# A change to a kernel

A Trainium2 kernel in raw Bass. Each change is traced through the code before it is run; then its result is given, and at the end why.

## The inputs

From the reference program:

~~~python
kernel_name = 'mk_dlrm_tower_d1_rec_r8_6a1820'
~~~

The reference program's inputs, by name, type and shape:

~~~text
dense_ctx: float32 [512, 16]
ids: int32 [512, 32]
tbl_0: float32 [125000, 32]
tbl_1: float32 [12500, 32]
tbl_2: float32 [125000, 32]
tbl_3: float32 [12500, 32]
tbl_4: float32 [125000, 32]
tbl_5: float32 [1000, 32]
tbl_6: float32 [1000, 32]
tbl_7: float32 [12500, 32]
tbl_8: float32 [1250, 32]
tbl_9: float32 [125000, 32]
tbl_10: float32 [1250, 32]
tbl_11: float32 [1250, 32]
tbl_12: float32 [1250, 32]
tbl_13: float32 [1000, 32]
tbl_14: float32 [125000, 32]
tbl_15: float32 [1250, 32]
tbl_16: float32 [125000, 32]
tbl_17: float32 [125000, 32]
tbl_18: float32 [1250, 32]
tbl_19: float32 [12500, 32]
tbl_20: float32 [1000, 32]
tbl_21: float32 [1250, 32]
tbl_22: float32 [1250, 32]
tbl_23: float32 [12500, 32]
tbl_24: float32 [12500, 32]
tbl_25: float32 [1250, 32]
tbl_26: float32 [1000, 32]
tbl_27: float32 [1000, 32]
tbl_28: float32 [12500, 32]
tbl_29: float32 [1000, 32]
tbl_30: float32 [1250, 32]
tbl_31: float32 [1000, 32]
W_top1: float32 [272, 512]
b_top1: float32 [512]
W_top2: float32 [512, 256]
b_top2: float32 [256]
W_top3: float32 [256, 1]
L0_rec_filter_0: float32 [1, 1024, 128]
L0_rec_filter_1: float32 [1, 4096, 128]
~~~

## The kernel

This version passes the check below.

~~~python
from contextlib import ExitStack
import concourse.bass as bass
from concourse import mybir
FIELDS, DIM, BATCH = 32, 32, 512
MAPS = 128
QUARTERS = 128 // FIELDS
ROWS = BATCH // QUARTERS
TILES = 4
CHUNKS = ROWS // TILES
COLS = TILES * 128
RUN = TILES * DIM
SHIFTS = 4
GROUPS = 4
BANK = 512
HEADS = BANK // MAPS
BANKS = FIELDS // HEADS
HALF = BANKS // 2
FEEDS = HALF * HEADS
DRING, ARING = 4, 2
CTX, TOP1, TOP2 = 16, 512, 256
T1, T2 = TOP1 // 128, TOP2 // 128
LEAD = 3
def dlrm_tower(nc, table, ids, offsets, dense, w0a, w0b, w0c, w1, wt1, bt1, wt2, bt2, wt3, select, out):
    fp32, f32r, i32 = mybir.dt.float32, mybir.dt.float32r, mybir.dt.int32
    ALU = mybir.AluOpType
    ACT = mybir.ActivationFunctionType
    AX = mybir.AxisListType
    with ExitStack() as ctx:
        def sb(name, shape, dt=fp32):
            return ctx.enter_context(nc.sbuf_tensor(name, shape, dt))
        def sem(name):
            return ctx.enter_context(nc.semaphore(name))
        x_rows = nc.dram_tensor("x_rows", (2, FIELDS + FIELDS // 2, COLS), fp32, kind="Internal").ap()
        raw_ids = sb("raw_ids", [128, ROWS], i32)
        offset = sb("offset", [128, 1], i32)
        all_ids = sb("all_ids", [128, ROWS], i32)
        row_ids = [sb(f"row_ids{p}", [128, TILES], i32) for p in range(2)]
        emb = [sb(f"emb{p}", [128, RUN]) for p in range(2)]
        weigh = [sb(f"weigh{p}", [128, TILES, FIELDS]) for p in range(2)]
        x_same = [sb(f"x_same{p}", [128, COLS]) for p in range(2)]
        x_shift = [sb(f"x_shift{p}", [128, GROUPS, COLS]) for p in range(2)]
        x_last = [sb(f"x_last{p}", [FIELDS, COLS]) for p in range(2)]
        z = [sb(f"z{p}", [128, GROUPS, COLS]) for p in range(2)]
        z_last = [sb(f"z_last{p}", [FIELDS, COLS]) for p in range(2)]
        v = sb("v", [128, GROUPS, MAPS])
        v_b = sb("v_b", [128, GROUPS, MAPS])
        v_last = sb("v_last", [FIELDS, MAPS])
        cur1 = [sb(f"cur1_{p}", [128, COLS]) for p in range(2)]
        cur_hi = [sb(f"cur_hi{p}", [128, COLS], f32r) for p in range(2)]
        cur_lo = [sb(f"cur_lo{p}", [128, COLS], f32r) for p in range(2)]
        w_raw = sb("w_raw", [128, FIELDS * MAPS])
        w_hi = sb("w_hi", [128, FIELDS * MAPS], f32r)
        w_lo = sb("w_lo", [128, FIELDS * MAPS], f32r)
        part = [sb(f"part{p}", [128, TILES, 2, MAPS]) for p in range(2)]
        prod = [sb(f"prod{p}", [128, FEEDS, MAPS]) for p in range(2)]
        side = [sb(f"side{p}", [128, TILES, MAPS]) for p in range(2)]
        both = sb("both", [128, TILES, MAPS])
        whole = sb("whole", [128, TILES, MAPS])
        cur2 = [sb(f"cur2_{p}", [128, TILES, MAPS]) for p in range(2)]
        sel = sb("sel", [128, QUARTERS])
        pool1 = sb("pool1", [128, BATCH])
        pool2 = sb("pool2", [128, BATCH])
        ctx_sb = sb("ctx_sb", [CTX, BATCH])
        wt1_sb = sb("wt1_sb", [128, 2, TOP1])
        wt1_ctx = sb("wt1_ctx", [CTX, TOP1])
        bt1_sb = sb("bt1_sb", [128, T1])
        wt2_sb = sb("wt2_sb", [128, T1, TOP2])
        bt2_sb = sb("bt2_sb", [128, T2])
        wt3_sb = sb("wt3_sb", [128, T2])
        h1 = sb("h1", [128, T1, BATCH])
        h2 = sb("h2", [128, T2, BATCH])
        y_sb = sb("y_sb", [1, BATCH])
        def ps(name):
            return ctx.enter_context(nc.psum_tensor(name, [128, BANK], fp32))
        t_dve = [ps(f"t_dve{r}") for r in range(DRING)]
        t_act = [ps(f"t_act{r}") for r in range(ARING)]
        acc1 = ps("acc1")
        acc_pool2 = ps("acc_pool2")
        ids_loaded, v_loaded, w_loaded, top_loaded = (
            sem("ids_loaded"), sem("v_loaded"), sem("w_loaded"), sem("top_loaded"))
        gathered = [sem(f"gathered{p}") for p in range(2)]
        rows_written = [sem(f"rows_written{p}") for p in range(2)]
        x_loaded = [sem(f"x_loaded{p}") for p in range(2)]
        out_written = sem("out_written")
        ids_ready = sem("ids_ready")
        row_ids_ready = sem("row_ids_ready")
        v_ready, wh_ready, wl_ready = sem("v_ready"), sem("wh_ready"), sem("wl_ready")
        weigh_ready = sem("weigh_ready")
        z_ready = sem("z_ready")
        layer1_done = sem("layer1_done")
        hi_ready, cur1_ready = sem("hi_ready"), sem("cur1_ready")
        lo_ready = sem("lo_ready")
        pool1_ready = sem("pool1_ready")
        dve_bank, act_bank = sem("dve_bank"), sem("act_bank")
        added = sem("added")
        weighed = sem("weighed")
        folded = sem("folded")
        side_ready = sem("side_ready")
        summed = sem("summed")
        cur2_ready = sem("cur2_ready")
        pool2_done = sem("pool2_done")
        pool2_ready = sem("pool2_ready")
        top1_done, top2_done, top3_done = sem("top1_done"), sem("top2_done"), sem("top3_done")
        h1_ready, h2_ready, y_ready = sem("h1_ready"), sem("h2_ready"), sem("y_ready")
        block = ctx.enter_context(nc.Block())
        def wait(eng, s, value):
            if not (isinstance(value, int) and value <= 0):
                eng.wait_ge(s, value)
        def over_chunks(eng, chunk, head=2, tail=2):
            for c in range(head):
                chunk(c, c % 2)
            with eng.Fori(head // 2, (CHUNKS - tail) // 2) as pair:
                for parity in range(2):
                    chunk(pair * 2 + parity, parity)
            for c in range(CHUNKS - tail, CHUNKS):
                chunk(c, c % 2)
        def before(c, parity):
            return (c - parity) // 2
        LOADS = 2 + GROUPS
        @block.sync
        def _(sp):
            sp.dma_start(raw_ids[:, :], ids).then_inc(ids_loaded, 16)
            sp.dma_start(offset[:, :], offsets).then_inc(ids_loaded, 16)
            def chunk(c, p):
                turn = before(c, p) + 1
                wait(sp, layer1_done, c - 1)
                sp.wait_ge(gathered[p], turn * (16 * TILES))
                rows = x_rows[p].rearrange("h (q c) -> q h c", q=QUARTERS)
                for q in range(QUARTERS):
                    sp.dma_start(rows[q, 0:FIELDS], emb[p][q * FIELDS:(q + 1) * FIELDS, :]).then_inc(rows_written[p], 16)
                for q in range(QUARTERS):
                    sp.dma_start(rows[q, FIELDS:FIELDS + FIELDS // 2],
                                 emb[p][q * FIELDS:q * FIELDS + FIELDS // 2, :]).then_inc(rows_written[p], 16)
                sp.wait_ge(rows_written[p], turn * (16 * 2 * QUARTERS))
                src = x_rows[p]
                first, stride = src.offset, COLS
                sp.dma_start(x_same[p][:, :],
                             bass.AP(src.tensor, first, [[0, SHIFTS], [stride, FIELDS], [1, COLS]])).then_inc(x_loaded[p], 16)
                for g in range(GROUPS):
                    sp.dma_start(x_shift[p][:, g, :],
                                 bass.AP(src.tensor, first + g * SHIFTS * stride,
                                         [[stride, SHIFTS], [stride, FIELDS], [1, COLS]])).then_inc(x_loaded[p], 16)
                sp.dma_start(x_last[p][:, :], src[FIELDS // 2:FIELDS + FIELDS // 2, :]).then_inc(x_loaded[p], 16)
            over_chunks(sp, chunk)
            sp.wait_ge(y_ready, 1)
            sp.dma_start(out, y_sb[:, :]).then_inc(out_written, 16)
            sp.wait_ge(out_written, 16)
        @block.gpsimd
        def _(pool):
            def stage(c, p):
                wait(pool, rows_written[p], before(c, p) * (16 * 2 * QUARTERS))
                wait(pool, weigh_ready, c - 1)
                nc.gpsimd.tensor_copy(row_ids[p][:, :], all_ids[:, bass.ds(c * TILES, TILES)]).then_inc(row_ids_ready, 1)
            def gather(p):
                for i in range(TILES):
                    nc.gpsimd.indirect_dma_start(
                        emb[p][:, i * DIM:(i + 1) * DIM], None, table,
                        bass.IndirectOffsetOnAxis(ap=row_ids[p][:, i:i + 1], axis=0)).then_inc(gathered[p], 16)
            def fold(c, i, p, staged=None):
                src = prod[i % 2]
                tile = c * TILES + i
                pool.wait_ge(weighed, (tile + 1) * HALF)
                left, step = FEEDS // 2, 0
                while left > 1:
                    nc.gpsimd.tensor_tensor(src[:, 0:left, :], src[:, 0:left, :], src[:, left:2 * left, :],
                                            ALU.add).then_inc(folded, 1)
                    step += 1
                    pool.wait_ge(folded, tile * 3 + step)
                    left //= 2
                if i == 0:
                    wait(pool, summed, (c - 1) * 2)
                if staged is not None:
                    pool.wait_ge(row_ids_ready, staged + 1)
                nc.gpsimd.tensor_tensor(side[p][:, i, :], src[:, 0, :], src[:, 1, :], ALU.add).then_inc(side_ready, 1)
            pool.wait_ge(ids_ready, 1)
            for c in range(LEAD):
                stage(c, c % 2)
                pool.wait_ge(row_ids_ready, c + 1)
                gather(c % 2)
            def chunk(c, p):
                ahead = not (isinstance(c, int) and c + LEAD >= CHUNKS)
                for i in range(TILES):
                    if ahead and i == 1:
                        stage(c + LEAD, (p + LEAD) % 2)
                    fold(c, i, p, staged=c + LEAD if ahead and i == 1 else None)
                    if ahead and i == 1:
                        gather((p + LEAD) % 2)
            over_chunks(pool, chunk, tail=4)
        @block.scalar
        def _(act):
            act.dma_start(v[:, :, :], w0a).then_inc(v_loaded, 16)
            act.dma_start(v_b[:, :, :], w0b).then_inc(v_loaded, 16)
            act.dma_start(v_last[:, :], w0c).then_inc(v_loaded, 16)
            for k in range(4):
                part_w = slice(k * FIELDS // 4, (k + 1) * FIELDS // 4)
                act.dma_start(w_raw[:, :].rearrange("m (h n) -> m h n", n=MAPS)[:, part_w, :],
                              w1[:, part_w, :]).then_inc(w_loaded, 16)
            act.dma_start(sel[:, :], select).then_inc(top_loaded, 16)
            act.dma_start(ctx_sb[:, :], dense).then_inc(top_loaded, 16)
            act.dma_start(wt1_sb[:, :, :], wt1[0:256, :].rearrange("(k p) n -> p k n", p=128)).then_inc(top_loaded, 16)
            act.dma_start(wt1_ctx[:, :], wt1[256:256 + CTX, :]).then_inc(top_loaded, 16)
            act.dma_start(bt1_sb[:, :], bt1).then_inc(top_loaded, 16)
            act.dma_start(wt2_sb[:, :, :], wt2.rearrange("(k p) n -> p k n", p=128)).then_inc(top_loaded, 16)
            act.dma_start(bt2_sb[:, :], bt2).then_inc(top_loaded, 16)
            act.dma_start(wt3_sb[:, :], wt3).then_inc(top_loaded, 16)
            act.wait_ge(w_loaded, 64)
            nc.scalar.activation(w_hi[:, :], w_raw[:, :], ACT.Copy).then_inc(wh_ready, 1)
            def relu1(c, p):
                act.wait_ge(layer1_done, c + 1)
                wait(act, act_bank, (c - 1) * (TILES * HALF))
                nc.scalar.activation(cur_hi[p][:, :].rearrange("m (i q d) -> m i q d", i=TILES, q=QUARTERS),
                                     acc1[:, :].rearrange("m (q i d) -> m i q d", i=TILES, q=QUARTERS),
                                     ACT.Relu).then_inc(hi_ready, 1)
                wait(act, pool1_ready, c - 1)
                nc.scalar.activation(cur1[p][:, :], acc1[:, :], ACT.Relu).then_inc(cur1_ready, 1)
            def weigh_tile(c, i, p):
                tile = c * TILES + i
                wait(act, side_ready, tile - 1)
                if i == 0:
                    act.wait_ge(weigh_ready, c + 1)
                for k in range(HALF):
                    act.wait_ge(act_bank, tile * HALF + k + 1)
                    for j in range(HEADS):
                        h = HEADS * (2 * k + 1) + j
                        last = nc.scalar.activation(prod[i % 2][:, HEADS * k + j, :],
                                                    t_act[k % ARING][:, j * MAPS:(j + 1) * MAPS], ACT.Copy,
                                                    scale=weigh[p][:, i, h:h + 1])
                    last.then_inc(weighed, 1)
            def chunk(c, p):
                for i in range(TILES):
                    weigh_tile(c, i, p)
                    if i == 1 and not (isinstance(c, int) and c + 1 >= CHUNKS):
                        relu1(c + 1, 1 - p)
            relu1(0, 0)
            over_chunks(act, chunk)
            act.wait_ge(top_loaded, 16 * 8)
            for f in range(T1):
                act.wait_ge(top1_done, f + 1)
                nc.scalar.activation(h1[:, f, :], t_dve[f][:, :], ACT.Relu, bias=bt1_sb[:, f:f + 1]).then_inc(h1_ready, 1)
            for f in range(T2):
                act.wait_ge(top2_done, f + 1)
                nc.scalar.activation(h2[:, f, :], t_act[f][:, :], ACT.Relu, bias=bt2_sb[:, f:f + 1]).then_inc(h2_ready, 1)
            act.wait_ge(top3_done, 1)
            nc.scalar.activation(y_sb[:, :], acc1[0:1, :], ACT.Copy).then_inc(y_ready, 1)
        @block.vector
        def _(dve):
            dve.wait_ge(ids_loaded, 32)
            nc.vector.tensor_tensor(all_ids[:, :], raw_ids[:, :], offset[:, 0:1].to_broadcast([128, ROWS]),
                                    ALU.add).then_inc(ids_ready, 1)
            def transpose(c, p):
                dve.wait_ge(gathered[p], (before(c, p) + 1) * (16 * TILES))
                wait(dve, weighed, (c - 1) * (TILES * HALF))
                wait(dve, added, (c - 1) * (TILES * FEEDS))
                nc.vector.transpose(weigh[p][:, :, :].rearrange("p i h -> p (i h)"), emb[p][:, :]).then_inc(weigh_ready, 1)
            def products(c, p, which):
                if which == 0:
                    dve.wait_ge(x_loaded[p], (before(c, p) + 1) * (16 * LOADS))
                    wait(dve, layer1_done, c - 1)
                if which < 2:
                    g = slice(which * 2, which * 2 + 2)
                    nc.vector.tensor_tensor(z[p][:, g, :], x_shift[p][:, g, :],
                                            x_same[p][:, None, :].to_broadcast([128, 2, COLS]),
                                            ALU.mult).then_inc(z_ready, 1)
                else:
                    nc.vector.tensor_tensor(z_last[p][:, :], x_last[p][:, :], x_same[p][0:FIELDS, :],
                                            ALU.mult).then_inc(z_ready, 1)
            def lower(c, p):
                dve.wait_ge(cur1_ready, c + 1)
                wait(dve, act_bank, (c - 1) * (TILES * HALF))
                nc.vector.tensor_tensor(
                    cur_lo[p][:, :].rearrange("m (i q d) -> m i q d", i=TILES, q=QUARTERS),
                    cur1[p][:, :].rearrange("m (q i d) -> m i q d", i=TILES, q=QUARTERS),
                    cur_hi[p][:, :].bitcast(fp32).rearrange("m (i q d) -> m i q d", i=TILES, q=QUARTERS),
                    ALU.subtract).then_inc(lo_ready, 1)
            def pooling1(c, p):
                dst = pool1[:, bass.ds(c * (TILES * QUARTERS), TILES * QUARTERS)]
                nc.vector.tensor_reduce(dst.rearrange("m (i q) -> m q i", q=QUARTERS),
                                        cur1[p][:, :].rearrange("m (q i d) -> m q i d", i=TILES, q=QUARTERS),
                                        AX.X, ALU.add).then_inc(pool1_ready, 1)
            def add_tile(c, i, p):
                tile = c * TILES + i
                if i == 0:
                    wait(dve, summed, (c - 1) * 2)
                    dve.wait_ge(weigh_ready, c + 1)
                for k in range(HALF):
                    dve.wait_ge(dve_bank, tile * HALF + k + 1)
                    for j in range(HEADS):
                        h, step = HEADS * 2 * k + j, HEADS * k + j
                        src = t_dve[k % DRING][:, j * MAPS:(j + 1) * MAPS]
                        dst = part[p][:, i, step % 2, :]
                        w = weigh[p][:, i, h:h + 1]
                        if step < 2:
                            nc.vector.tensor_scalar(dst, src, w, None, ALU.mult).then_inc(added, 1)
                        else:
                            dve.wait_ge(added, tile * FEEDS + step - 1)
                            nc.vector.scalar_tensor_tensor(dst, src, w, dst, ALU.mult, ALU.add).then_inc(added, 1)
            def finish(c, p):
                dve.wait_ge(added, (c + 1) * (TILES * FEEDS))
                nc.vector.tensor_tensor(both[:, :, :], part[p][:, :, 0, :], part[p][:, :, 1, :], ALU.add).then_inc(summed, 1)
                dve.wait_ge(side_ready, (c + 1) * TILES)
                dve.wait_ge(summed, c * 2 + 1)
                nc.vector.tensor_tensor(whole[:, :, :], both[:, :, :], side[p][:, :, :], ALU.add).then_inc(summed, 1)
                dve.wait_ge(summed, c * 2 + 2)
                wait(dve, pool2_done, c - 1)
                nc.vector.tensor_scalar(cur2[p][:, :, :], whole[:, :, :], 0.0, None, ALU.max).then_inc(cur2_ready, 1)
            def pooling2(c, p):
                dve.wait_ge(pool2_done, c + 1)
                width = TILES * QUARTERS
                nc.vector.tensor_copy(pool2[:, bass.ds(c * width, width)],
                                      acc_pool2[:, 0:width]).then_inc(pool2_ready, 1)
            dve.wait_ge(v_loaded, 48)
            for s in range(1, SHIFTS):
                rows = slice(s * FIELDS, (s + 1) * FIELDS)
                nc.vector.tensor_tensor(v[rows, 0, :], v[rows, 0, :], v_b[rows, 0, :], ALU.add).then_inc(v_ready, 1)
            nc.vector.tensor_tensor(v[:, 1:GROUPS, :], v[:, 1:GROUPS, :], v_b[:, 1:GROUPS, :], ALU.add).then_inc(v_ready, 1)
            transpose(0, 0)
            for which in range(3):
                products(0, 0, which)
            dve.wait_ge(wh_ready, 1)
            nc.vector.tensor_tensor(w_lo[:, :], w_raw[:, :], w_hi[:, :].bitcast(fp32), ALU.subtract).then_inc(wl_ready, 1)
            lower(0, 0)
            pooling1(0, 0)
            for which in range(3):
                products(1, 1, which)
            def chunk(c, p):
                fixed = isinstance(c, int)
                more1, more2 = not (fixed and c + 1 >= CHUNKS), not (fixed and c + 2 >= CHUNKS)
                add_tile(c, 0, p)
                if not (fixed and c == 0):
                    finish(c - 1, 1 - p)
                add_tile(c, 1, p)
                if more1:
                    transpose(c + 1, 1 - p)
                if more2:
                    products(c + 2, p, 0)
                add_tile(c, 2, p)
                if more1:
                    lower(c + 1, 1 - p)
                    pooling1(c + 1, 1 - p)
                if not (fixed and c == 0):
                    pooling2(c - 1, 1 - p)
                add_tile(c, 3, p)
                if more2:
                    products(c + 2, p, 1)
                    products(c + 2, p, 2)
            over_chunks(dve, chunk)
            finish(CHUNKS - 1, (CHUNKS - 1) % 2)
            pooling2(CHUNKS - 1, (CHUNKS - 1) % 2)
        @block.tensor
        def _(pe):
            def layer1(c, p, groups):
                if groups[0] == 0:
                    pe.wait_ge(z_ready, c * 3 + 3)
                    wait(pe, lo_ready, c)
                    wait(pe, cur1_ready, c)
                for g in groups:
                    if g < GROUPS:
                        last = nc.tensor.matmul(acc1[:, :], v[:, g, :], z[p][:, g, :], start=g == 0, stop=False)
                    else:
                        last = nc.tensor.matmul(acc1[:, :], v_last[:, :], z_last[p][:, :], start=False, stop=True)
                if groups[-1] == GROUPS:
                    last.then_inc(layer1_done, 1)
            def layer2(c, i, p):
                tile = c * TILES + i
                cols = slice(i * 128, (i + 1) * 128)
                if i == 0:
                    pe.wait_ge(hi_ready, c + 1)
                    pe.wait_ge(lo_ready, c + 1)
                for k in range(BANKS):
                    n = tile * HALF + k // 2
                    if k % 2 == 0:
                        bank, done = t_dve[(k // 2) % DRING], dve_bank
                        wait(pe, added, (n - DRING + 1) * HEADS)
                    else:
                        bank, done = t_act[(k // 2) % ARING], act_bank
                        wait(pe, weighed, n - ARING + 1)
                    w = slice(k * BANK, (k + 1) * BANK)
                    nc.tensor.matmul(bank[:, :], cur_hi[p][:, cols], w_hi[:, w], start=True, stop=False)
                    nc.tensor.matmul(bank[:, :], cur_hi[p][:, cols], w_lo[:, w], start=False, stop=False)
                    nc.tensor.matmul(bank[:, :], cur_lo[p][:, cols], w_hi[:, w], start=False, stop=True).then_inc(done, 1)
            def pooling(c, p):
                pe.wait_ge(cur2_ready, c + 1)
                wait(pe, pool2_ready, c)
                for i in range(TILES):
                    last = nc.tensor.matmul(acc_pool2[:, i * QUARTERS:(i + 1) * QUARTERS], cur2[p][:, i, :], sel[:, :],
                                            start=True, stop=True)
                last.then_inc(pool2_done, 1)
            pe.wait_ge(v_ready, SHIFTS)
            layer1(0, 0, range(GROUPS + 1))
            pe.wait_ge(wl_ready, 1)
            pe.wait_ge(top_loaded, 16 * 8)
            def chunk(c, p):
                fixed = isinstance(c, int)
                more = not (fixed and c + 1 >= CHUNKS)
                layer2(c, 0, p)
                if more:
                    layer1(c + 1, 1 - p, range(0, 2))
                layer2(c, 1, p)
                if more:
                    layer1(c + 1, 1 - p, range(2, GROUPS + 1))
                layer2(c, 2, p)
                if not (fixed and c == 0):
                    pooling(c - 1, 1 - p)
                layer2(c, 3, p)
            over_chunks(pe, chunk)
            pooling(CHUNKS - 1, (CHUNKS - 1) % 2)
            pe.wait_ge(added, CHUNKS * TILES * FEEDS)
            pe.wait_ge(weighed, CHUNKS * TILES * HALF)
            pe.wait_ge(pool1_ready, CHUNKS)
            pe.wait_ge(pool2_ready, CHUNKS)
            for f in range(T1):
                cols = slice(f * 128, (f + 1) * 128)
                nc.tensor.matmul(t_dve[f][:, :], wt1_ctx[:, cols], ctx_sb[:, :], start=True, stop=False)
                nc.tensor.matmul(t_dve[f][:, :], wt1_sb[:, 0, cols], pool1[:, :], start=False, stop=False)
                nc.tensor.matmul(t_dve[f][:, :], wt1_sb[:, 1, cols], pool2[:, :], start=False,
                                 stop=True).then_inc(top1_done, 1)
            for f in range(T2):
                for k in range(T1):
                    if f == 0:
                        pe.wait_ge(h1_ready, k + 1)
                    last = nc.tensor.matmul(t_act[f][:, :], wt2_sb[:, k, f * 128:(f + 1) * 128], h1[:, k, :],
                                            start=k == 0, stop=k == T1 - 1)
                last.then_inc(top2_done, 1)
            for k in range(T2):
                pe.wait_ge(h2_ready, k + 1)
                last = nc.tensor.matmul(acc1[0:1, :], wt3_sb[:, k:k + 1], h2[:, k, :], start=k == 0, stop=k == T2 - 1)
            last.then_inc(top3_done, 1)
def kernel(**inputs):
    import numpy as np
    import concourse.bacc as bacc
    from concourse import mybir
    from concourse.bass_utils import run_bass_kernel_spmd
    def host(name):
        return np.asarray(inputs[name])
    tables = [host(f"tbl_{f}") for f in range(FIELDS)]
    starts = np.concatenate([[0], np.cumsum([t.shape[0] for t in tables])[:-1]]).astype(np.int32)
    shift, field = np.arange(SHIFTS * GROUPS)[:, None], np.arange(FIELDS)[None, :]
    w0 = host("L0_rec_filter_0").reshape(FIELDS, FIELDS, MAPS)
    def by_group(a):
        return a.reshape(GROUPS, SHIFTS * FIELDS, MAPS).transpose(1, 0, 2)
    arrays = {
        "table": np.concatenate(tables),
        "ids": host("ids").reshape(QUARTERS, ROWS, FIELDS).transpose(0, 2, 1).reshape(128, ROWS),
        "offsets": np.tile(starts, QUARTERS)[:, None],
        "dense": host("dense_ctx").reshape(QUARTERS, ROWS, CTX).transpose(2, 1, 0).reshape(CTX, BATCH),
        "w0a": by_group(w0[field, (field + shift) % FIELDS]),
        "w0b": by_group(w0[(field + shift) % FIELDS, field]),
        "w0c": w0[np.arange(FIELDS), (np.arange(FIELDS) + FIELDS // 2) % FIELDS],
        "w1": host("L0_rec_filter_1").reshape(FIELDS, MAPS, MAPS).transpose(1, 0, 2),
        "wt1": host("W_top1"),
        "bt1": host("b_top1").reshape(T1, 128).T,
        "wt2": host("W_top2"),
        "bt2": host("b_top2").reshape(T2, 128).T,
        "wt3": host("W_top3").reshape(T2, 128).T,
        "select": np.repeat(np.eye(QUARTERS, dtype=np.float32), DIM, axis=0),
    }
    nc = bacc.Bacc("TRN2", target_bir_lowering=False, num_devices=1)
    given, args = {}, []
    for name, a in arrays.items():
        a = np.ascontiguousarray(a)
        given[f"{name}_dram"] = a
        args.append(nc.dram_tensor(f"{name}_dram", a.shape, mybir.dt.from_np(a.dtype), kind="ExternalInput").ap())
    args.append(nc.dram_tensor("y_dram", (1, BATCH), mybir.dt.float32, kind="ExternalOutput").ap())
    dlrm_tower(nc, *args)
    result = run_bass_kernel_spmd(nc, [given], core_ids=[0])
    y = result.results[0]["y_dram"]
    return y.reshape(ROWS, QUARTERS).T.reshape(BATCH, 1)
~~~

## The check

Each version is built for the chip and then run in the instruction-level simulator with its race detector on. The run must end, and the outputs must be finite and agree with the reference within bounds. A version can fail by a data race, a semaphore race, a deadlock, NaN or inf, wrong values, a read of memory that it has not written, or a refusal by the build. The simulator fills memory that was never written with NaN and refuses most reads of bytes that still belong to an earlier tile.

## Change 1, to the kernel above

~~~diff
--- before.py
+++ after.py
@@ -17,8 +17,10 @@
 HALF = BANKS // 2
 FEEDS = HALF * HEADS
 DRING, ARING = 4, 2
+TOP_PARTS = [slice(0, BATCH - TILES * QUARTERS), slice(BATCH - TILES * QUARTERS, BATCH)]
 CTX, TOP1, TOP2 = 16, 512, 256
 T1, T2 = TOP1 // 128, TOP2 // 128
+FOLDS = [(slice(2, 9), slice(9, 16)), (slice(2, 5), slice(5, 8)), (slice(2, 4), slice(4, 9, 4))]
 LEAD = 3
 def dlrm_tower(nc, table, ids, offsets, dense, w0a, w0b, w0c, w1, wt1, bt1, wt2, bt2, wt3, select, out):
     fp32, f32r, i32 = mybir.dt.float32, mybir.dt.float32r, mybir.dt.int32
@@ -39,12 +41,14 @@
         weigh = [sb(f"weigh{p}", [128, TILES, FIELDS]) for p in range(2)]
         x_same = [sb(f"x_same{p}", [128, COLS]) for p in range(2)]
         x_shift = [sb(f"x_shift{p}", [128, GROUPS, COLS]) for p in range(2)]
-        x_last = [sb(f"x_last{p}", [FIELDS, COLS]) for p in range(2)]
+        x_last = [sb(f"x_last{p}", [3 * FIELDS, COLS]) for p in range(2)]
         z = [sb(f"z{p}", [128, GROUPS, COLS]) for p in range(2)]
-        z_last = [sb(f"z_last{p}", [FIELDS, COLS]) for p in range(2)]
+        z_last = [sb(f"z_last{p}", [3 * FIELDS, COLS]) for p in range(2)]
+        z_parts = [sb(f"z_parts{p}", [3 * FIELDS, COLS], f32r) for p in range(2)]
         v = sb("v", [128, GROUPS, MAPS])
         v_b = sb("v_b", [128, GROUPS, MAPS])
-        v_last = sb("v_last", [FIELDS, MAPS])
+        v_last = sb("v_last", [3 * FIELDS, MAPS])
+        v_parts = sb("v_parts", [3 * FIELDS, MAPS], f32r)
         cur1 = [sb(f"cur1_{p}", [128, COLS]) for p in range(2)]
         cur_hi = [sb(f"cur_hi{p}", [128, COLS], f32r) for p in range(2)]
         cur_lo = [sb(f"cur_lo{p}", [128, COLS], f32r) for p in range(2)]
@@ -76,8 +80,8 @@
         t_act = [ps(f"t_act{r}") for r in range(ARING)]
         acc1 = ps("acc1")
         acc_pool2 = ps("acc_pool2")
-        ids_loaded, v_loaded, w_loaded, top_loaded = (
-            sem("ids_loaded"), sem("v_loaded"), sem("w_loaded"), sem("top_loaded"))
+        ids_loaded, v_loaded, w_loaded, sel_loaded, top_loaded = (
+            sem("ids_loaded"), sem("v_loaded"), sem("w_loaded"), sem("sel_loaded"), sem("top_loaded"))
         gathered = [sem(f"gathered{p}") for p in range(2)]
         rows_written = [sem(f"rows_written{p}") for p in range(2)]
         x_loaded = [sem(f"x_loaded{p}") for p in range(2)]
@@ -87,6 +91,8 @@
         v_ready, wh_ready, wl_ready = sem("v_ready"), sem("wh_ready"), sem("wl_ready")
         weigh_ready = sem("weigh_ready")
         z_ready = sem("z_ready")
+        z_rounded = sem("z_rounded")
+        z_parts_ready = sem("z_parts_ready")
         layer1_done = sem("layer1_done")
         hi_ready, cur1_ready = sem("hi_ready"), sem("cur1_ready")
         lo_ready = sem("lo_ready")
@@ -106,9 +112,11 @@
         def wait(eng, s, value):
             if not (isinstance(value, int) and value <= 0):
                 eng.wait_ge(s, value)
-        def over_chunks(eng, chunk, head=2, tail=2):
+        def over_chunks(eng, chunk, head=2, tail=2, after_head=None):
             for c in range(head):
                 chunk(c, c % 2)
+            if after_head is not None:
+                after_head()
             with eng.Fori(head // 2, (CHUNKS - tail) // 2) as pair:
                 for parity in range(2):
                     chunk(pair * 2 + parity, parity)
@@ -126,12 +134,11 @@
                 wait(sp, layer1_done, c - 1)
                 sp.wait_ge(gathered[p], turn * (16 * TILES))
                 rows = x_rows[p].rearrange("h (q c) -> q h c", q=QUARTERS)
-                for q in range(QUARTERS):
-                    sp.dma_start(rows[q, 0:FIELDS], emb[p][q * FIELDS:(q + 1) * FIELDS, :]).then_inc(rows_written[p], 16)
+                sp.dma_start(rows[:, 0:FIELDS], emb[p][:, :]).then_inc(rows_written[p], 16)
                 for q in range(QUARTERS):
                     sp.dma_start(rows[q, FIELDS:FIELDS + FIELDS // 2],
                                  emb[p][q * FIELDS:q * FIELDS + FIELDS // 2, :]).then_inc(rows_written[p], 16)
-                sp.wait_ge(rows_written[p], turn * (16 * 2 * QUARTERS))
+                sp.wait_ge(rows_written[p], turn * (16 * (1 + QUARTERS)))
                 src = x_rows[p]
                 first, stride = src.offset, COLS
                 sp.dma_start(x_same[p][:, :],
@@ -140,15 +147,25 @@
                     sp.dma_start(x_shift[p][:, g, :],
                                  bass.AP(src.tensor, first + g * SHIFTS * stride,
                                          [[stride, SHIFTS], [stride, FIELDS], [1, COLS]])).then_inc(x_loaded[p], 16)
-                sp.dma_start(x_last[p][:, :], src[FIELDS // 2:FIELDS + FIELDS // 2, :]).then_inc(x_loaded[p], 16)
-            over_chunks(sp, chunk)
+                sp.dma_start(x_last[p][:, :],
+                             bass.AP(src.tensor, first + FIELDS // 2 * stride,
+                                     [[0, 3], [stride, FIELDS], [1, COLS]])).then_inc(x_loaded[p], 16)
+            def top_loads():
+                sp.dma_start(ctx_sb[:, :], dense).then_inc(top_loaded, 16)
+                sp.dma_start(wt1_sb[:, :, :], wt1[0:256, :].rearrange("(k p) n -> p k n", p=128)).then_inc(top_loaded, 16)
+                sp.dma_start(wt1_ctx[:, :], wt1[256:256 + CTX, :]).then_inc(top_loaded, 16)
+                sp.dma_start(bt1_sb[:, :], bt1).then_inc(top_loaded, 16)
+                sp.dma_start(wt2_sb[:, :, :], wt2.rearrange("(k p) n -> p k n", p=128)).then_inc(top_loaded, 16)
+                sp.dma_start(bt2_sb[:, :], bt2).then_inc(top_loaded, 16)
+                sp.dma_start(wt3_sb[:, :], wt3).then_inc(top_loaded, 16)
+            over_chunks(sp, chunk, after_head=top_loads)
             sp.wait_ge(y_ready, 1)
             sp.dma_start(out, y_sb[:, :]).then_inc(out_written, 16)
             sp.wait_ge(out_written, 16)
         @block.gpsimd
         def _(pool):
             def stage(c, p):
-                wait(pool, rows_written[p], before(c, p) * (16 * 2 * QUARTERS))
+                wait(pool, rows_written[p], before(c, p) * (16 * (1 + QUARTERS)))
                 wait(pool, weigh_ready, c - 1)
                 nc.gpsimd.tensor_copy(row_ids[p][:, :], all_ids[:, bass.ds(c * TILES, TILES)]).then_inc(row_ids_ready, 1)
             def gather(p):
@@ -156,27 +173,32 @@
                     nc.gpsimd.indirect_dma_start(
                         emb[p][:, i * DIM:(i + 1) * DIM], None, table,
                         bass.IndirectOffsetOnAxis(ap=row_ids[p][:, i:i + 1], axis=0)).then_inc(gathered[p], 16)
+            def lower_last(c, p):
+                low = slice(0, FIELDS)
+                pool.wait_ge(z_rounded, c + 1)
+                nc.gpsimd.tensor_tensor(z_parts[p][low, :], z_last[p][low, :], z_parts[p][low, :].bitcast(fp32),
+                                        ALU.subtract).then_inc(z_parts_ready, 1)
             def fold(c, i, p, staged=None):
                 src = prod[i % 2]
                 tile = c * TILES + i
                 pool.wait_ge(weighed, (tile + 1) * HALF)
-                left, step = FEEDS // 2, 0
-                while left > 1:
-                    nc.gpsimd.tensor_tensor(src[:, 0:left, :], src[:, 0:left, :], src[:, left:2 * left, :],
-                                            ALU.add).then_inc(folded, 1)
-                    step += 1
-                    pool.wait_ge(folded, tile * 3 + step)
-                    left //= 2
+                for step, (dst, other) in enumerate(FOLDS):
+                    if step > 0:
+                        pool.wait_ge(folded, tile * len(FOLDS) + step)
+                    nc.gpsimd.tensor_tensor(src[:, dst, :], src[:, dst, :], src[:, other, :], ALU.add).then_inc(folded, 1)
+                pool.wait_ge(folded, (tile + 1) * len(FOLDS))
                 if i == 0:
                     wait(pool, summed, (c - 1) * 2)
                 if staged is not None:
                     pool.wait_ge(row_ids_ready, staged + 1)
-                nc.gpsimd.tensor_tensor(side[p][:, i, :], src[:, 0, :], src[:, 1, :], ALU.add).then_inc(side_ready, 1)
+                nc.gpsimd.tensor_tensor(side[p][:, i, :], src[:, 2, :], src[:, 3, :], ALU.add).then_inc(side_ready, 1)
             pool.wait_ge(ids_ready, 1)
             for c in range(LEAD):
                 stage(c, c % 2)
                 pool.wait_ge(row_ids_ready, c + 1)
                 gather(c % 2)
+            lower_last(0, 0)
+            lower_last(1, 1)
             def chunk(c, p):
                 ahead = not (isinstance(c, int) and c + LEAD >= CHUNKS)
                 for i in range(TILES):
@@ -185,24 +207,20 @@
                     fold(c, i, p, staged=c + LEAD if ahead and i == 1 else None)
                     if ahead and i == 1:
                         gather((p + LEAD) % 2)
+                if not (isinstance(c, int) and c + 2 >= CHUNKS):
+                    lower_last(c + 2, p)
             over_chunks(pool, chunk, tail=4)
         @block.scalar
         def _(act):
             act.dma_start(v[:, :, :], w0a).then_inc(v_loaded, 16)
             act.dma_start(v_b[:, :, :], w0b).then_inc(v_loaded, 16)
-            act.dma_start(v_last[:, :], w0c).then_inc(v_loaded, 16)
+            act.dma_start(v_last[:, :], bass.AP(w0c.tensor, w0c.offset, [[0, 3], [MAPS, FIELDS], [1, MAPS]])
+                          ).then_inc(v_loaded, 16)
+            act.dma_start(sel[:, :], select).then_inc(sel_loaded, 16)
             for k in range(4):
                 part_w = slice(k * FIELDS // 4, (k + 1) * FIELDS // 4)
                 act.dma_start(w_raw[:, :].rearrange("m (h n) -> m h n", n=MAPS)[:, part_w, :],
                               w1[:, part_w, :]).then_inc(w_loaded, 16)
-            act.dma_start(sel[:, :], select).then_inc(top_loaded, 16)
-            act.dma_start(ctx_sb[:, :], dense).then_inc(top_loaded, 16)
-            act.dma_start(wt1_sb[:, :, :], wt1[0:256, :].rearrange("(k p) n -> p k n", p=128)).then_inc(top_loaded, 16)
-            act.dma_start(wt1_ctx[:, :], wt1[256:256 + CTX, :]).then_inc(top_loaded, 16)
-            act.dma_start(bt1_sb[:, :], bt1).then_inc(top_loaded, 16)
-            act.dma_start(wt2_sb[:, :, :], wt2.rearrange("(k p) n -> p k n", p=128)).then_inc(top_loaded, 16)
-            act.dma_start(bt2_sb[:, :], bt2).then_inc(top_loaded, 16)
-            act.dma_start(wt3_sb[:, :], wt3).then_inc(top_loaded, 16)
             act.wait_ge(w_loaded, 64)
             nc.scalar.activation(w_hi[:, :], w_raw[:, :], ACT.Copy).then_inc(wh_ready, 1)
             def relu1(c, p):
@@ -213,15 +231,20 @@
                                      ACT.Relu).then_inc(hi_ready, 1)
                 wait(act, pool1_ready, c - 1)
                 nc.scalar.activation(cur1[p][:, :], acc1[:, :], ACT.Relu).then_inc(cur1_ready, 1)
+            def round_last(c, p):
+                act.wait_ge(z_ready, c * 3 + 1)
+                wait(act, layer1_done, c - 1)
+                nc.scalar.activation(z_parts[p][:, :], z_last[p][:, :], ACT.Copy).then_inc(z_rounded, 1)
             def weigh_tile(c, i, p):
                 tile = c * TILES + i
                 wait(act, side_ready, tile - 1)
+                wait(act, added, (tile - 2) * FEEDS + 2)
                 if i == 0:
                     act.wait_ge(weigh_ready, c + 1)
                 for k in range(HALF):
                     act.wait_ge(act_bank, tile * HALF + k + 1)
                     for j in range(HEADS):
-                        h = HEADS * (2 * k + 1) + j
+                        h = HEADS * 2 * k + j
                         last = nc.scalar.activation(prod[i % 2][:, HEADS * k + j, :],
                                                     t_act[k % ARING][:, j * MAPS:(j + 1) * MAPS], ACT.Copy,
                                                     scale=weigh[p][:, i, h:h + 1])
@@ -231,16 +254,23 @@
                     weigh_tile(c, i, p)
                     if i == 1 and not (isinstance(c, int) and c + 1 >= CHUNKS):
                         relu1(c + 1, 1 - p)
+                    if i == 2 and not (isinstance(c, int) and c + 2 >= CHUNKS):
+                        round_last(c + 2, p)
+            round_last(0, 0)
             relu1(0, 0)
+            round_last(1, 1)
             over_chunks(act, chunk)
-            act.wait_ge(top_loaded, 16 * 8)
-            for f in range(T1):
-                act.wait_ge(top1_done, f + 1)
-                nc.scalar.activation(h1[:, f, :], t_dve[f][:, :], ACT.Relu, bias=bt1_sb[:, f:f + 1]).then_inc(h1_ready, 1)
-            for f in range(T2):
-                act.wait_ge(top2_done, f + 1)
-                nc.scalar.activation(h2[:, f, :], t_act[f][:, :], ACT.Relu, bias=bt2_sb[:, f:f + 1]).then_inc(h2_ready, 1)
-            act.wait_ge(top3_done, 1)
+            act.wait_ge(top_loaded, 16 * 7)
+            for turn, cols in enumerate(TOP_PARTS):
+                for f in range(T1):
+                    act.wait_ge(top1_done, turn * T1 + f + 1)
+                    nc.scalar.activation(h1[:, f, cols], t_dve[f][:, cols], ACT.Relu,
+                                         bias=bt1_sb[:, f:f + 1]).then_inc(h1_ready, 1)
+                for f in range(T2):
+                    act.wait_ge(top2_done, turn * T2 + f + 1)
+                    nc.scalar.activation(h2[:, f, cols], t_act[f][:, cols], ACT.Relu,
+                                         bias=bt2_sb[:, f:f + 1]).then_inc(h2_ready, 1)
+            act.wait_ge(top3_done, 2)
             nc.scalar.activation(y_sb[:, :], acc1[0:1, :], ACT.Copy).then_inc(y_ready, 1)
         @block.vector
         def _(dve):
@@ -253,7 +283,7 @@
                 wait(dve, added, (c - 1) * (TILES * FEEDS))
                 nc.vector.transpose(weigh[p][:, :, :].rearrange("p i h -> p (i h)"), emb[p][:, :]).then_inc(weigh_ready, 1)
             def products(c, p, which):
-                if which == 0:
+                if which == 2:
                     dve.wait_ge(x_loaded[p], (before(c, p) + 1) * (16 * LOADS))
                     wait(dve, layer1_done, c - 1)
                 if which < 2:
@@ -262,7 +292,7 @@
                                             x_same[p][:, None, :].to_broadcast([128, 2, COLS]),
                                             ALU.mult).then_inc(z_ready, 1)
                 else:
-                    nc.vector.tensor_tensor(z_last[p][:, :], x_last[p][:, :], x_same[p][0:FIELDS, :],
+                    nc.vector.tensor_tensor(z_last[p][:, :], x_last[p][:, :], x_same[p][0:3 * FIELDS, :],
                                             ALU.mult).then_inc(z_ready, 1)
             def lower(c, p):
                 dve.wait_ge(cur1_ready, c + 1)
@@ -285,12 +315,15 @@
                 for k in range(HALF):
                     dve.wait_ge(dve_bank, tile * HALF + k + 1)
                     for j in range(HEADS):
-                        h, step = HEADS * 2 * k + j, HEADS * k + j
+                        h, step = HEADS * (2 * k + 1) + j, HEADS * k + j
                         src = t_dve[k % DRING][:, j * MAPS:(j + 1) * MAPS]
                         dst = part[p][:, i, step % 2, :]
                         w = weigh[p][:, i, h:h + 1]
                         if step < 2:
-                            nc.vector.tensor_scalar(dst, src, w, None, ALU.mult).then_inc(added, 1)
+                            if step == 0:
+                                dve.wait_ge(weighed, tile * HALF + 1)
+                            nc.vector.scalar_tensor_tensor(dst, src, w, prod[i % 2][:, step, :],
+                                                           ALU.mult, ALU.add).then_inc(added, 1)
                         else:
                             dve.wait_ge(added, tile * FEEDS + step - 1)
                             nc.vector.scalar_tensor_tensor(dst, src, w, dst, ALU.mult, ALU.add).then_inc(added, 1)
@@ -313,14 +346,19 @@
                 rows = slice(s * FIELDS, (s + 1) * FIELDS)
                 nc.vector.tensor_tensor(v[rows, 0, :], v[rows, 0, :], v_b[rows, 0, :], ALU.add).then_inc(v_ready, 1)
             nc.vector.tensor_tensor(v[:, 1:GROUPS, :], v[:, 1:GROUPS, :], v_b[:, 1:GROUPS, :], ALU.add).then_inc(v_ready, 1)
+            nc.vector.tensor_copy(v_parts[:, :], v_last[:, :]).then_inc(v_ready, 1)
+            low = slice(2 * FIELDS, 3 * FIELDS)
+            dve.wait_ge(v_ready, SHIFTS + 1)
+            nc.vector.tensor_tensor(v_parts[low, :], v_last[low, :], v_parts[low, :].bitcast(fp32),
+                                    ALU.subtract).then_inc(v_ready, 1)
             transpose(0, 0)
-            for which in range(3):
-                products(0, 0, which)
             dve.wait_ge(wh_ready, 1)
             nc.vector.tensor_tensor(w_lo[:, :], w_raw[:, :], w_hi[:, :].bitcast(fp32), ALU.subtract).then_inc(wl_ready, 1)
+            for which in (2, 0, 1):
+                products(0, 0, which)
             lower(0, 0)
             pooling1(0, 0)
-            for which in range(3):
+            for which in (2, 0, 1):
                 products(1, 1, which)
             def chunk(c, p):
                 fixed = isinstance(c, int)
@@ -332,6 +370,7 @@
                 if more1:
                     transpose(c + 1, 1 - p)
                 if more2:
+                    products(c + 2, p, 2)
                     products(c + 2, p, 0)
                 add_tile(c, 2, p)
                 if more1:
@@ -342,7 +381,6 @@
                 add_tile(c, 3, p)
                 if more2:
                     products(c + 2, p, 1)
-                    products(c + 2, p, 2)
             over_chunks(dve, chunk)
             finish(CHUNKS - 1, (CHUNKS - 1) % 2)
             pooling2(CHUNKS - 1, (CHUNKS - 1) % 2)
@@ -350,16 +388,17 @@
         def _(pe):
             def layer1(c, p, groups):
                 if groups[0] == 0:
-                    pe.wait_ge(z_ready, c * 3 + 3)
                     wait(pe, lo_ready, c)
                     wait(pe, cur1_ready, c)
                 for g in groups:
                     if g < GROUPS:
-                        last = nc.tensor.matmul(acc1[:, :], v[:, g, :], z[p][:, g, :], start=g == 0, stop=False)
+                        if g % 2 == 0:
+                            pe.wait_ge(z_ready, c * 3 + 2 + g // 2)
+                        nc.tensor.matmul(acc1[:, :], v[:, g, :], z[p][:, g, :], start=g == 0, stop=False)
                     else:
-                        last = nc.tensor.matmul(acc1[:, :], v_last[:, :], z_last[p][:, :], start=False, stop=True)
-                if groups[-1] == GROUPS:
-                    last.then_inc(layer1_done, 1)
+                        pe.wait_ge(z_parts_ready, c + 1)
+                        nc.tensor.matmul(acc1[:, :], v_parts[:, :], z_parts[p][:, :], start=False,
+                                         stop=True).then_inc(layer1_done, 1)
             def layer2(c, i, p):
                 tile = c * TILES + i
                 cols = slice(i * 128, (i + 1) * 128)
@@ -368,7 +407,7 @@
                     pe.wait_ge(lo_ready, c + 1)
                 for k in range(BANKS):
                     n = tile * HALF + k // 2
-                    if k % 2 == 0:
+                    if k % 2 == 1:
                         bank, done = t_dve[(k // 2) % DRING], dve_bank
                         wait(pe, added, (n - DRING + 1) * HEADS)
                     else:
@@ -385,10 +424,10 @@
                     last = nc.tensor.matmul(acc_pool2[:, i * QUARTERS:(i + 1) * QUARTERS], cur2[p][:, i, :], sel[:, :],
                                             start=True, stop=True)
                 last.then_inc(pool2_done, 1)
-            pe.wait_ge(v_ready, SHIFTS)
+            pe.wait_ge(v_ready, SHIFTS + 2)
             layer1(0, 0, range(GROUPS + 1))
             pe.wait_ge(wl_ready, 1)
-            pe.wait_ge(top_loaded, 16 * 8)
+            pe.wait_ge(sel_loaded, 16)
             def chunk(c, p):
                 fixed = isinstance(c, int)
                 more = not (fixed and c + 1 >= CHUNKS)
@@ -403,28 +442,32 @@
                     pooling(c - 1, 1 - p)
                 layer2(c, 3, p)
             over_chunks(pe, chunk)
-            pooling(CHUNKS - 1, (CHUNKS - 1) % 2)
-            pe.wait_ge(added, CHUNKS * TILES * FEEDS)
-            pe.wait_ge(weighed, CHUNKS * TILES * HALF)
+            pe.wait_ge(top_loaded, 16 * 7)
             pe.wait_ge(pool1_ready, CHUNKS)
-            pe.wait_ge(pool2_ready, CHUNKS)
-            for f in range(T1):
-                cols = slice(f * 128, (f + 1) * 128)
-                nc.tensor.matmul(t_dve[f][:, :], wt1_ctx[:, cols], ctx_sb[:, :], start=True, stop=False)
-                nc.tensor.matmul(t_dve[f][:, :], wt1_sb[:, 0, cols], pool1[:, :], start=False, stop=False)
-                nc.tensor.matmul(t_dve[f][:, :], wt1_sb[:, 1, cols], pool2[:, :], start=False,
-                                 stop=True).then_inc(top1_done, 1)
-            for f in range(T2):
-                for k in range(T1):
-                    if f == 0:
-                        pe.wait_ge(h1_ready, k + 1)
-                    last = nc.tensor.matmul(t_act[f][:, :], wt2_sb[:, k, f * 128:(f + 1) * 128], h1[:, k, :],
-                                            start=k == 0, stop=k == T1 - 1)
-                last.then_inc(top2_done, 1)
-            for k in range(T2):
-                pe.wait_ge(h2_ready, k + 1)
-                last = nc.tensor.matmul(acc1[0:1, :], wt3_sb[:, k:k + 1], h2[:, k, :], start=k == 0, stop=k == T2 - 1)
-            last.then_inc(top3_done, 1)
+            for turn, cols in enumerate(TOP_PARTS):
+                if turn == 1:
+                    pooling(CHUNKS - 1, (CHUNKS - 1) % 2)
+                pe.wait_ge(pool2_ready, CHUNKS - 1 + turn)
+                for f in range(T1):
+                    pe.wait_ge(added, (CHUNKS * TILES * HALF - DRING + f + 1) * HEADS)
+                    rows = slice(f * 128, (f + 1) * 128)
+                    nc.tensor.matmul(t_dve[f][:, cols], wt1_ctx[:, rows], ctx_sb[:, cols], start=True, stop=False)
+                    nc.tensor.matmul(t_dve[f][:, cols], wt1_sb[:, 0, rows], pool1[:, cols], start=False, stop=False)
+                    nc.tensor.matmul(t_dve[f][:, cols], wt1_sb[:, 1, rows], pool2[:, cols], start=False,
+                                     stop=True).then_inc(top1_done, 1)
+                pe.wait_ge(weighed, CHUNKS * TILES * HALF)
+                for f in range(T2):
+                    for k in range(T1):
+                        if f == 0:
+                            pe.wait_ge(h1_ready, turn * T1 + k + 1)
+                        last = nc.tensor.matmul(t_act[f][:, cols], wt2_sb[:, k, f * 128:(f + 1) * 128], h1[:, k, cols],
+                                                start=k == 0, stop=k == T1 - 1)
+                    last.then_inc(top2_done, 1)
+                for k in range(T2):
+                    pe.wait_ge(h2_ready, turn * T2 + k + 1)
+                    last = nc.tensor.matmul(acc1[0:1, cols], wt3_sb[:, k:k + 1], h2[:, k, cols],
+                                            start=k == 0, stop=k == T2 - 1)
+                last.then_inc(top3_done, 1)
 def kernel(**inputs):
     import numpy as np
     import concourse.bacc as bacc
~~~

### Trace

1. The diff, hunk by hunk.
- Constants `TOP_PARTS` (columns 0:496 and 496:512) and `FOLDS` (slots of `prod`).
- `x_last`, `z_last`, `v_last` grow to 96 partitions; new `z_parts` (two) and `v_parts`, f32r.
- Semaphores `sel_loaded`, `z_rounded`, `z_parts_ready`; `over_chunks` gains `after_head`.
- SP: four row writes become one, so 5 increments per turn; `x_last` is loaded three times over; seven top loads move to SP.
- Pool: `lower_last`, and folds over slots 2..15.
- ACT: `round_last`, a wait on `added`, even head banks, a split top part.
- DVE: product order 2, 0, 1; odd head banks; steps 0 and 1 add `prod` slots 0 and 1; `v_parts` built.
- PE: finer `z_ready` waits, an f32r last matmul, swapped banks, split top MLP.

2. Values of `FOLDS`. Constants are HEADS 4, HALF 4, FEEDS 16, CHUNKS 32. Step 0 does 2..8 += 9..15 (seven slots). Step 1 does 2..4 += 5..7. Slots 2, 3, 4, 8 remain; `slice(4, 9, 4)` names 4 and 8, so 2 += 4 and 3 += 8. `side` takes 2 + 3. All of 2..15 is summed once. The waits are `tile * 3 + step`, then `(tile + 1) * 3`: tile 0 waits 1, 2, 3; tile 127 ends at 384. Each in-place step follows its predecessor's completion.

3. Slots 0 and 1 of `prod`. ACT writes them at k=0 and increments `weighed` on j=3. DVE waits `weighed >= tile * HALF + 1`, which is that increment; ACT is strict FIFO. Pool no longer touches them. Could ACT overwrite them for tile+2 too early? `wait(act, added, (tile - 2) * FEEDS + 2)` asks 2 at tile 2, 18 at tile 3, 2002 at tile 127: exactly the two reading steps of two tiles earlier. `side_ready >= tile - 1` covers the other slots. The new DVE instruction has one PSUM tensor, one SBUF tensor and a [128,1] SBUF scalar, both SBUF operands starting at partition 0. The Trainium skill allows at most one PSUM tensor input, so this is legal.

4. Bank swap. PE sends even k to `t_act` and odd k to `t_dve`. ACT uses `h = HEADS * 2 * k + j`, DVE `HEADS * (2 * k + 1) + j`: consistent. Does the swap break `wait(act, act_bank, (c - 1) * (TILES * HALF))` in `relu1`? The last matmuls of a chunk are now k=7 on a DVE bank, and they still read `cur_hi` after `act_bank` reached its count. However, `relu1(c+1)` also waits `layer1_done >= c + 2`, incremented by a matmul issued after `layer2(c,1)`, hence after all of `layer2(c-1,3)`. The Trainium skill's TensorE page says matmuls complete in program order. `lower` follows `cur1_ready`, which follows that. The hazard on `cur_hi` and `cur_lo` is closed, though by another semaphore.

5. Rows and loads. `rows[:, 0:FIELDS]` runs q, h, c as 4 x 32 x 128, and `emb[p]` has partition q*32+h and 128 columns: same order. Five writes give 80 per turn; SP waits `turn * 80` and `stage` waits `before * 80`. `x_loaded` still gets 1+4+1 = 6 DMAs, matching `LOADS`. `x_last` reads rows 16..47 three times; rows 32..47 are the copies of fields 0..15. `x_same[p][0:96]` repeats the fields every 32 partitions, so the product is right in all three blocks. `v_last` is likewise tripled with `[[0, 3], [MAPS, FIELDS], [1, MAPS]]`, and three DMAs keep `v_loaded` at 48.

6. The three-part product. ACT rounds all 96 rows of `z_parts`; Pool makes rows 0..31 the remainder. `v_parts` holds rounded values in rows 0..63 and the remainder in 64..95. Contraction gives lo*hi + hi*hi + hi*lo, the three-term split. `v_ready` reaches 4 with the old adds, 5 with the copy, which DVE waits for (`SHIFTS + 1`), and 6 with the subtract; PE waits 6. The operands of that subtract all start at partition 64. Pool's operands are in SBUF on its own partitions 0..31. K=96 from partition 0 into one bank continues the group opened at g=0.

7. Order of z. Products run 2, 0, 1, so chunk c yields c*3+1, +2, +3. `round_last` waits c*3+1; PE waits c*3+2 at g=0 and c*3+3 at g=2. Chunk 1: 4, 5, 6. Can `z_last[p]` be overwritten while ACT or Pool reads it? `products(c+2, p, 2)` waits `layer1_done >= c + 1`; that matmul waited `z_parts_ready >= c + 1`, which Pool gives after `z_rounded`. The same chain protects `z_parts[p]` in `round_last(c+2)`, and `x_last`, `x_same` and `x_shift` against SP.

8. Deadlock at the start. DVE: transpose(0), w_lo, products(0). ACT: w_hi, `round_last(0)`, `relu1(0)`. Pool: three gathers; `stage(2)` needs `rows_written[0]` 80 and `weigh_ready` 1, both available; then `lower_last(0)`. PE finishes layer1(0), ACT gives cur1, DVE does lower(0) and products(1), ACT `round_last(1)`, Pool `lower_last(1)`. No cycle.

9. Deadlock in a middle trip, c=10. ACT after tile (10,2) waits `z_ready` 37 from `products(12, 0, 2)`, which DVE reaches after `add_tile(10,1)`. That needs ACT tile (10,1), already issued, and `x_loaded` of chunk 12, whose gather came in Pool chunk 9. Pool's `lower_last(12)` comes after fold (10,3). ACT tile (11,1) needs only side (10,3), which precedes it; tile (11,2) needs side (11,0), after `lower_last(12)`, whose rounding was earlier on ACT. DVE `finish(9)` needs `side_ready` 40, which Pool chunk 9 completes. No cycle. At the end, `round_last` and `lower_last` stop at c=29 on both engines: 32 each.

10. Top part. Part 0 waits `pool2_ready` 31, given by `pooling2(30)` in DVE chunk 31, which writes columns up to 496. `added >= (509 + f) * 4` is the last read of `t_dve[f]` by n = 508+f; `weighed` 512 frees `t_act`. `acc1` is free since `lo_ready` 32 follows `cur1_ready` 32. In part 1, does `start=True` in `t_dve[f]` meet ACT still reading? PE passed `h1_ready` 4 and `h2_ready` 2 in part 0, so those reads ended. In `acc1` the second start clears bits only; the Trainium skill's PSUM page says data remain, so columns 0:496 stay for the read after `top3_done` 2. `pooling(31)` stands before part 1, and DVE's `finish(31)` waits nothing from it. Counts: `top1_done` 8, `top2_done` 4, `top3_done` 2 agree.

11. Loads and space. Seven DMAs raise `top_loaded` to 112 and both waiters ask 112; `sel` has its own 16 before `pooling`. Space grows by about 4.5 KiB per partition to roughly 182 KiB, below about 208.

12. Weighing. No fault was found. The riskiest access is the DVE read of `prod` slots 0 and 1, closed by `weighed >= tile * HALF + 1` and the ACT wait on `added`; next is the `cur_hi` rewrite, closed by `layer1_done`. Residual doubt lies in builder acceptance of Pool writing f32r and of the stepped slice. The forecast is a pass.

Verdict before the run: it passes the check (chance of passing: 88 in 100).

### Result

The version passed the check.

## Why change 1 passed

A near version failed with a data race:

~~~text
RaceCondition: Serialization hazard (Pool instruction with Q7 core 2 reading SBUF partitions 32-47 then Pool instruction with Q7 core 0 reading SBUF partitions 32-47): the earlier instruction completes at semaphore $105 >= 128 and engine Pool has only waited for $105 >= 64 when the current instruction issues; two Q7 cores both reading, or both writing, the same 16 SBUF partitions at the same time can corrupt data and hang the Pool engine (seen on trn2 hardware). Make the Pool engine wait for the earlier instruction's completion before it issues the current one.
Earlier instruction:
[cut]
~~~

From that version to this one:

~~~diff
--- before.py
+++ after.py
@@ -175,7 +175,7 @@
                         bass.IndirectOffsetOnAxis(ap=row_ids[p][:, i:i + 1], axis=0)).then_inc(gathered[p], 16)
             def lower_last(c, p):
-                mid = slice(FIELDS, 2 * FIELDS)
+                low = slice(0, FIELDS)
                 pool.wait_ge(z_rounded, c + 1)
-                nc.gpsimd.tensor_tensor(z_parts[p][mid, :], z_last[p][mid, :], z_parts[p][mid, :].bitcast(fp32),
+                nc.gpsimd.tensor_tensor(z_parts[p][low, :], z_last[p][low, :], z_parts[p][low, :].bitcast(fp32),
                                         ALU.subtract).then_inc(z_parts_ready, 1)
             def fold(c, i, p, staged=None):
~~~

The new Pool instruction in `lower_last` works on 32 partitions, and nothing makes Pool wait for all of its own earlier gathers before issuing it. Before `lower_last(0, 0)`, Pool has issued `gather(0)` for chunk 2; the chain through `z_rounded` proves only the chunk 0 gathers on `emb[0]`. Four gathers of 16 make 64, and eight make 128, so the message's `$105` is likely `gathered[0]` and the earlier instruction likely a chunk 2 gather; the message does not name the pair.

The deciding rule is from the message: two Q7 cores must not both read, or both write, the same 16 partitions at once, and cores count from the operand's start partition. With `mid = slice(FIELDS, 2 * FIELDS)`, core 0 takes partitions 32-47, which core 2 of a start-0 instruction may still be reading. `low = slice(0, FIELDS)` gives core 0 partitions 0-15 and core 1 partitions 16-31, as in the gathers and folds that start at 0, so each group stays with one core.

The arithmetic permits this choice: the remainder of z stands in rows 0..31, facing rounded `v_parts`, while `v_parts` keeps its remainder in rows 64..95. All three product terms survive.

The trace in hindsight. The trace passed the change without closing the deciding risk. Step 6 came nearest, with "Pool's operands are in SBUF on its own partitions 0..31", but never compared Q7 cores between neighbouring Pool instructions or asked whether the chunk 2 gathers had finished. Step 12 ranked `prod` slots 0 and 1 and `cur_hi` as riskiest instead.

The recounts hold: fold waits end at 384, `added` asks 2002 at tile 127, chunk 12 gives `z_ready` 37, and space totals 186452 bytes, about 182 KiB.

The pass settles for the build and simulator the doubts about Pool writing f32r and the stepped slice; a chip run is not run.

To carry over. When a Pool compute instruction on part of the partitions is added, count its Q7 cores from its start partition and compare them with Pool instructions, gathers included, whose completion Pool has not yet waited for.
